# A change to a kernel

A Trainium2 kernel in Tile for eight cores. Each change is traced through the code before it is run; then its result is given, and at the end why.

## The inputs

From the reference program:

~~~python
kernel_name = 'mk_seq_preln_d1_jaxref_r2_58f5d5'
~~~

The reference program's inputs, by name, type and shape, before any split over the cores:

~~~text
L0_attn_hidden_states: bfloat16 [4, 1024, 1024]
L0_attn_Wq: bfloat16 [1024, 1024]
L0_attn_bq: bfloat16 [1024]
L0_attn_Wk: bfloat16 [1024, 1024]
L0_attn_bk: bfloat16 [1024]
L0_attn_Wv: bfloat16 [1024, 1024]
L0_attn_bv: bfloat16 [1024]
L0_ffn_weight: bfloat16 [1024, 1024]
L0_ffn_scale_weight: bfloat16 [1024]
L0_ffn_bias: bfloat16 [1024]
~~~

## The kernel

This version passes the check below.

~~~python
import concourse.bass as bass
from concourse import mybir
from concourse.masks import make_identity
from concourse.kernels.custom_comms.mesh import (
    tile_mesh_allgather_device,
    tile_mesh_alltoall_device,
)
F32 = mybir.dt.float32
BF = mybir.dt.bfloat16
ALU = mybir.AluOpType
ACT = mybir.ActivationFunctionType
AX = mybir.AxisListType
GROUP = [list(range(8))]
HEADS = ("core_b", "hbm")
def input_shard_spec():
    return {
        "L0_attn_hidden_states": ("core_a", None, None),
        "L0_attn_Wq": (None, HEADS),
        "L0_attn_Wk": (None, HEADS),
        "L0_attn_Wv": (None, HEADS),
        "L0_attn_bq": (HEADS,),
        "L0_attn_bk": (HEADS,),
        "L0_attn_bv": (HEADS,),
    }
def kernel(tc, ins, outs):
    nc = tc.nc
    x = ins["L0_attn_hidden_states"]
    out = outs[0]
    P = 128
    with (
        tc.sbuf_pool(name="const", bufs=1) as cp,
        tc.sbuf_pool(name="work", bufs=1) as wp,
        tc.sbuf_pool(name="stream", bufs=3) as sp,
        tc.psum_pool(name="psum", bufs=2) as pp,
        tc.tile_pool(name="dram", bufs=1, space=bass.MemoryType.DRAM) as dp,
    ):
        def ps(tag, shape, dt, bufs):
            return pp.tile(shape, dt, name=tag, tag=tag, bufs=bufs)
        ident = cp.tile([P, P], BF, name="ident")
        make_identity(nc, ident[:])
        strip = cp.tile([P, 64], BF, name="strip")
        nc.vector.memset(strip[:], 0.0)
        for s in range(2):
            nc.vector.memset(strip[64 * s : 64 * s + 64, 31 + s : 32 + s], 1.0)
        pfx = cp.tile([32, 32], BF, name="pfx")
        nc.vector.memset(pfx[:], 0.0)
        for c in (8, 16, 24):
            nc.vector.tensor_tensor(pfx[:, c:32], pfx[:, c:32], ident[0:32, 0 : 32 - c], op=ALU.add)
        forced = cp.tile([32, 256], F32, name="forced")
        nc.vector.memset(forced[:], 0.0)
        nc.vector.memset(forced[:, 255:256], 1.0)
        nc.vector.memset(forced[0:24, 255:256], 0.0)
        nc.vector.memset(forced[0:8, 0:1], 1.0)
        iota1 = cp.tile([P, 64], BF, name="iota1")
        nc.gpsimd.iota(iota1[:], pattern=[[1, 64]], base=1, channel_multiplier=0,
                       allow_small_or_imprecise_dtypes=True)
        mhalf = cp.tile([P, 8], F32, name="mhalf")
        nc.vector.memset(mhalf[:], -0.5)
        W = {}
        for k in "qkv":
            W[k] = cp.tile([P, 8, 256], BF, name="w" + k)
        def load_w(k):
            nc.scalar.dma_start(out=W[k][:], in_=ins["L0_attn_W" + k].rearrange("(a p) c -> p a c", p=P))
        def load_x(p, t):
            xx = sp.tile([P, 1024], BF, name="xt", tag="xt", bufs=4)
            nc.sync.dma_start(out=xx[:], in_=x[p, t * P : (t + 1) * P, :])
            return xx
        xt0 = [load_x(0, t) for t in range(4)]
        load_w("q")
        brow = cp.tile([P, 2, 2], BF, name="brow")
        with nc.allow_non_contiguous_dma(reason="small bias columns"):
            nc.scalar.dma_start(out=brow[:, 0, :], in_=ins["L0_attn_bq"].rearrange("(m p) -> p m", p=P))
            nc.scalar.dma_start(out=brow[:, 1, :], in_=ins["L0_attn_bk"].rearrange("(m p) -> p m", p=P))
        bcol = cp.tile([P, 2, 2], F32, name="bcol")
        nc.vector.tensor_copy(bcol[:], brow[:])
        load_w("k")
        load_w("v")
        pid = nc.sync.partition_id()
        col0 = (pid % 4) * 256
        bvb = cp.tile([P, 256], BF, name="bvb")
        fbb = cp.tile([P, 1024], BF, name="fbb")
        scl_b = cp.tile([P, 8], BF, name="scl_b")
        scl = cp.tile([P, 8], F32, name="scl")
        def layer_norm(src, dst):
            st = sp.tile([P, 2, 6], F32, name="st")
            for c in range(2):
                nc.vector.bn_stats(st[:, c, :], src[:, c * 512 : (c + 1) * 512])
            mv = sp.tile([P, 2], F32, name="mv")
            nc.vector.bn_aggr(mv[:], st[:])
            rs2 = sp.tile([P, 1], F32, name="rs2")
            nc.vector.tensor_scalar(mv[:, 1:2], mv[:, 1:2], 1e-5, None, op0=ALU.add)
            nc.gpsimd.tensor_tensor(rs2[:], mv[:, 1:2], mhalf[:, 0:1], op=ALU.pow)
            nc.vector.tensor_scalar(dst, src, mv[:, 0:1], rs2[:, 0:1], op0=ALU.subtract, op1=ALU.mult)
        def transpose8(src, dst3, eng):
            tp = ps("tp", [P, 8, P], BF, 2)
            for a in range(8):
                nc.tensor.transpose(tp[:, a, :], src[:, a * P : (a + 1) * P], ident[:])
            if eng == 0:
                nc.vector.tensor_copy(dst3, tp[:])
            else:
                nc.scalar.copy(dst3, tp[:])
        pts = [cp.tile([P, 8, 256], BF, name=f"pt{i}") for i in range(2)]
        for t in pts:
            nc.gpsimd.memset(t[64:128, 0, 0:128], 0.0)
            nc.gpsimd.memset(t[0:64, 0, 128:256], 0.0)
        QA = cp.tile([65, 4, 1024], BF, name="QA")
        KA = cp.tile([65, 4, 1024], BF, name="KA")
        nc.gpsimd.memset(KA[64:65, :, :], 1.0)
        VAs = [cp.tile([P, 8, 4, 65], BF, name=f"VA{i}") for i in range(2)]
        for t in VAs:
            nc.gpsimd.memset(t[:, :, :, 64:65], 1.0)
        gblk = [cp.tile([P, P], BF, name=f"gblk{i}") for i in range(2)]
        for t in gblk:
            nc.gpsimd.memset(t[:], 0.0)
        def vkeys(j):
            return slice(j * P - 64, j * P + 64)
        def big(name):
            return sp.tile([P, 8, 1024], BF, name=name, tag="big", bufs=2)
        xnT = [None, None]
        QT = [wp.tile([P, 2, 1024], BF, name=f"QT{i}") for i in range(2)]
        KT = [wp.tile([P, 2, 1024], BF, name=f"KT{i}") for i in range(2)]
        ul = [wp.tile([P, 8, 256], BF, name=f"ul{i}") for i in range(2)]
        q2s = [None, None]
        nmx = [wp.tile([P, 4, 8], BF, name=f"nmx{i}") for i in range(2)]
        def ln_x(p):
            xnT[p] = big(f"xnT{p}")
            for t in range(8):
                xx = xt0[t] if p == 0 and t < 4 else load_x(p, t)
                xn = sp.tile([P, 1024], BF, name="xn", tag="xn", bufs=2)
                layer_norm(xx[:], xn[:])
                transpose8(xn[:], xnT[p][:, :, t * P : (t + 1) * P], 1)
                yield
        def proj(p, k, bi, dst, halves=(0, 1)):
            for n in halves:
                for m in range(2):
                    acc = ps("mm", [P, 512], F32, 2)
                    for a in range(8):
                        nc.tensor.matmul(acc[:], W[k][:, a, m * P : (m + 1) * P],
                                         xnT[p][:, a, n * 512 : (n + 1) * 512], start=a == 0, stop=a == 7)
                    d = slice(n * 512, (n + 1) * 512)
                    nc.scalar.activation(dst[:, m, d], acc[:], ACT.Identity, bias=bcol[:, bi, m : m + 1])
                    if k == "q":
                        nc.scalar.activation(q2s[p][:, m, d], acc[:], ACT.Square, bias=bcol[:, bi, m : m + 1])
                    yield
        def alloc_q2(p):
            q2s[p] = sp.tile([P, 2, 1024], BF, name="q2", tag="t4", bufs=3)
        def do_q(p, halves=(0, 1)):
            return proj(p, "q", 0, QT[p], halves)
        def qa(p):
            for s in range(2):
                nc.sync.dma_start(out=QA[0:64, s::2, :], in_=QT[p][64 * s : 64 * s + 64, :, :])
        def do_k(p):
            return proj(p, "k", 1, KT[p])
        def ka(p):
            for s in range(2):
                nc.sync.dma_start(out=KA[0:64, s::2, :], in_=KT[p][64 * s : 64 * s + 64, :, :])
        def do_v(p):
            for j in range(8):
                acc = ps("mm", [P, 512], F32, 2)
                for a in range(8):
                    if j == 0:
                        for s in range(2):
                            nc.tensor.matmul(acc[64 * s : 64 * s + 64, 0:256], xnT[p][:, a, 960 * s : 960 * s + 64],
                                             W["v"][:, a, :], start=a == 0, stop=a == 7)
                    else:
                        nc.tensor.matmul(acc[:, 0:256], xnT[p][:, a, vkeys(j)], W["v"][:, a, :],
                                         start=a == 0, stop=a == 7)
                nc.scalar.copy(VAs[p][:, j, :, 0:64], acc[:, 0:256].rearrange("p (h d) -> p h d", d=64))
                yield
        def pass1(p):
            for m in range(2):
                for i in range(4):
                    accs = [ps("sc", [P, 512], F32, 2), ps("gs", [P, 512], F32, 2)]
                    for bb in range(2):
                        b = 2 * i + bb
                        for s in range(2):
                            q = QT[p][64 * s : 64 * s + 64, m, b * P : (b + 1) * P]
                            o = accs[s][:, bb * 256 : (bb + 1) * 256]
                            kk = KT[p][64 * s : 64 * s + 64, m, :]
                            if b == 0:
                                nc.tensor.matmul(o[:, 64:256], q, kk[:, 0:192], start=True, stop=True)
                                nc.tensor.matmul(o[:, 0:64], q, kk[:, 0:64], start=True, stop=True)
                            elif b == 7:
                                nc.tensor.matmul(o[:, 0:192], q, kk[:, 832:1024], start=True, stop=True)
                                nc.tensor.matmul(o[:, 192:256], q, kk[:, 960:1024], start=True, stop=True)
                            else:
                                nc.tensor.matmul(o, q, kk[:, b * P - 64 : b * P + 192], start=True, stop=True)
                    for s in range(2):
                        nc.vector.tensor_reduce(nmx[p][:, 2 * m + s, 2 * i : 2 * i + 2],
                                                accs[s][:].rearrange("p (b k) -> p b k", k=256),
                                                axis=AX.X, op=ALU.max, negate=True)
                    yield
                maxrow(p, m)
        def maxrow(p, m):
            tpm = ps("tp", [P, 8, P], BF, 2)
            nc.tensor.transpose(tpm[0:16, 0, :], nmx[p][:, 2 * m : 2 * m + 2, :].rearrange("p h b -> p (h b)"),
                                ident[:])
            nmT = sp.tile([16, P], BF, name="nmT", bufs=4)
            nc.vector.tensor_copy(nmT[:], tpm[0:16, 0, :])
            nmTs[p, m] = nmT
        nmTs = {}
        def put_max(p):
            for m in range(2):
                nc.sync.dma_start(out=QA[64:65, 2 * m : 2 * m + 2, :].rearrange("o h (b q) -> o (h b) q", q=P),
                                  in_=nmTs[p, m][:])
        def pass2(p):
            VA = VAs[p]
            for h in range(4):
                pt = pts[h % 2]
                for i in range(4):
                    acc = ps("sc", [P, 512], F32, 2)
                    for jj in range(2):
                        j = 2 * i + jj
                        o = acc[:, jj * 256 : (jj + 1) * 256]
                        if j == 0:
                            for s in range(2):
                                nc.tensor.matmul(o[64 * s : 64 * s + 64, s * P : (s + 1) * P],
                                                 KA[:, h, 960 * s : 960 * s + 64], QA[:, h, 896 * s : 896 * s + P],
                                                 start=True, stop=True)
                        else:
                            nc.tensor.matmul(o, KA[:, h, vkeys(j)], QA[:, h, (j - 1) * P : (j + 1) * P],
                                             start=True, stop=True)
                    if i == 0:
                        nc.scalar.activation(pt[0:64, 0, 0:128], acc[0:64, 0:128], ACT.Exp, scale=0.125)
                        nc.scalar.activation(pt[64:128, 0, 128:256], acc[64:128, 128:256], ACT.Exp, scale=0.125)
                        nc.scalar.activation(pt[:, 1, :], acc[:, 256:512], ACT.Exp, scale=0.125)
                    else:
                        nc.scalar.activation(pt[:, 2 * i : 2 * i + 2, :].rearrange("p a k -> p (a k)"), acc[:],
                                             ACT.Exp, scale=0.125)
                    if i % 2:
                        yield
                for i in range(2):
                    pvb = ps("mm", [P, 512], F32, 2)
                    pv = pvb[:, 0:260].rearrange("p (b d) -> p b d", d=65)
                    for bb in range(4):
                        b = 4 * i + bb
                        nc.tensor.matmul(pv[:, bb, :], pt[:, b, (0 if b == 0 else 128) : (128 if b == 0 else 256)],
                                         VA[:, b, h, :], start=True, stop=False)
                        j = (b + 1) % 8
                        hs = 128 if b == 7 else 0
                        nc.tensor.matmul(pv[:, bb, :], pt[:, j, hs : hs + 128], VA[:, j, h, :], start=False, stop=True)
                    rv = sp.tile([P, 4, 1], F32, name="rv")
                    nc.vector.reciprocal(rv[:], pv[:, :, 64:65])
                    nc.vector.tensor_tensor(rv[:], rv[:], nmk[:, p, 4 * i : 4 * i + 4, h], op=ALU.mult)
                    nc.vector.tensor_tensor(ul[p][:, 4 * i : 4 * i + 4, h * 64 : h * 64 + 64], pv[:, :, 0:64],
                                            rv[:].to_broadcast([P, 4, 64]), op=ALU.mult)
                    yield
                if h % 2:
                    hs = slice((h // 2) * P, (h // 2 + 1) * P)
                    nc.gpsimd.tensor_tensor(ul[p][:, :, hs], ul[p][:, :, hs], xs[p][:, :, hs], op=ALU.add)
        def norms():
            n2 = wp.tile([32, 256], F32, name="n2")
            acc = ps("mm", [P, 512], F32, 2)
            k = 0
            for p in range(2):
                for m in range(2):
                    for c in range(4):
                        o = 8 * c + 4 * p + 2 * m
                        nc.tensor.matmul(acc[0:32, 0:256], strip[:, 31 - o : 63 - o],
                                         q2s[p][:, m, c * 256 : (c + 1) * 256], start=k == 0, stop=k == 15)
                        k += 1
            nc.scalar.copy(n2[:], acc[0:32, 0:256])
            return n2
        cdram = dp.tile([32, 64], F32, name="cdram")
        rkT = wp.tile([P, 2, 8, 4, 1], BF, name="rkT")
        nmk = wp.tile([P, 2, 8, 4, 1], F32, name="nmk")
        def topk(n2):
            nw = [wp.tile([32, 256], F32, name=f"nw{i}") for i in range(2)]
            def rounds(src, dst):
                for r in range(8):
                    nc.vector.max(dst[:, r * 8 : r * 8 + 8], src[:])
                    if r < 7:
                        nc.vector.match_replace(nw[r % 2][:], dst[:, r * 8 : r * 8 + 8], src[:], -1.0)
                        src = nw[r % 2]
                    yield
            c64 = wp.tile([32, 64], F32, name="c64")
            yield from rounds(n2, c64)
            nc.sync.dma_start(out=cdram[:], in_=c64[:])
            cand = wp.tile([32, 256], F32, name="cand")
            for c in range(4):
                (nc.sync if c % 2 else nc.scalar).dma_start(
                    out=cand[8 * c : 8 * c + 8, :].rearrange("r (c k) -> r c k", k=64),
                    in_=cdram[:].rearrange("(c r) k -> r c k", r=8))
            for _ in range(9):
                yield
            m8 = wp.tile([32, 64], F32, name="m8")
            yield from rounds(cand, m8)
            mask = nw[0]
            nc.vector.scalar_tensor_tensor(mask[:], n2[:], m8[:, 61:62], forced[:], op0=ALU.is_ge, op1=ALU.max)
            rank = nw[1]
            nc.vector.tensor_tensor_scan(rank[:], mask[:], mask[:], 0.0, op0=ALU.add, op1=ALU.max)
            cnt = wp.tile([32, 1], BF, name="cnt")
            nc.vector.tensor_copy(cnt[:], rank[:, 255:256])
            acc = ps("mm", [P, 512], F32, 2)
            nc.tensor.matmul(acc[0:32, 0:1], pfx[:], cnt[:], start=True, stop=True)
            off = wp.tile([32, 1], F32, name="off")
            nc.vector.tensor_copy(off[:], acc[0:32, 0:1])
            nc.vector.scalar_tensor_tensor(rank[:], rank[:], off[:, 0:1], mask[:], op0=ALU.add, op1=ALU.mult)
            rk = wp.tile([32, 256], BF, name="rk")
            nc.vector.scalar_tensor_tensor(rk[:], rank[:], 64.0, rank[:], op0=ALU.is_le, op1=ALU.mult)
            tpr = ps("tp", [P, 8, P], BF, 2)
            for f in range(2):
                nc.tensor.transpose(tpr[:, f, 0:32], rk[:, f * P : (f + 1) * P], ident[0:32, 0:32])
            for p in range(2):
                nc.vector.tensor_copy(rkT[:, p, :, :, 0].rearrange("q (c f) h -> q f c h", f=2),
                                      tpr[:, 0:2, 0:32].rearrange("q f (c u h) -> q u f c h", u=2, h=4)[:, p])
            nc.vector.tensor_scalar(nmk[:], rkT[:], 0.0, None, op0=ALU.is_equal)
            yield
        Ss = [wp.tile([P, 8, 4, 64], BF, name=f"S{p}") for p in range(2)]
        def onehot(p):
            for b in range(8):
                nc.vector.tensor_tensor(Ss[p][:, b], rkT[:, p, b].to_broadcast([P, 4, 64]),
                                        iota1[:].unsqueeze(1).to_broadcast([P, 4, 64]), op=ALU.is_equal)
        STs = {}
        def qtok(p, m):
            tpq = ps("tp", [P, 8, P], BF, 2)
            for b in range(8):
                nc.tensor.transpose(tpq[:, b, :], QT[p][:, m, b * P : (b + 1) * P], ident[:])
            Qk = sp.tile([P, 8, P], BF, name="Qk", bufs=2)
            nc.scalar.copy(Qk[:], tpq[:])
            return Qk
        def global_a(p, m):
            S = Ss[p]
            Qk = qtok(p, m)
            yield
            qg = ps("mm", [P, 512], F32, 2)
            for b in range(8):
                nc.tensor.matmul(qg[:, 0:128], Qk[:, b, :],
                                 S[:, b, 2 * m : 2 * m + 2, :].rearrange("p h g -> p (h g)"),
                                 start=b == 0, stop=b == 7)
            QgT = sp.tile([P, 64], BF, name="QgT", bufs=2)
            for s in range(2):
                nc.vector.tensor_copy(QgT[64 * s : 64 * s + 64, :], qg[64 * s : 64 * s + 64, 64 * s : 64 * s + 64])
            yield
            gm = sp.tile([P, 2], F32, name="gm", bufs=2)
            accs = []
            for n in range(2):
                acc = ps("gs", [P, 512], F32, 2)
                accs.append(acc)
                for s in range(2):
                    hp = slice(64 * s, 64 * s + 64)
                    nc.tensor.matmul(acc[hp, :], QgT[hp, :], KT[p][hp, m, n * 512 : (n + 1) * 512],
                                     start=True, stop=True)
                nc.vector.tensor_reduce(gm[:, n : n + 1], acc[:], axis=AX.X, op=ALU.max)
            gn = sp.tile([P, 1], F32, name="gn", bufs=2)
            nc.vector.tensor_scalar(gn[:], gm[:, 0:1], gm[:, 1:2], -0.125, op0=ALU.max, op1=ALU.mult)
            yield
            tps = ps("tp", [P, 8, P], BF, 2)
            for b in range(8):
                nc.tensor.transpose(tps[:, b, :], S[:, b, 2 * m : 2 * m + 2, :].rearrange("p h g -> p (h g)"),
                                    ident[:])
            ST = sp.tile([P, 8, P], BF, name="ST", bufs=4)
            nc.scalar.copy(ST[:], tps[:])
            yield
            Pg = sp.tile([P, 1024], BF, name="Pg", bufs=2)
            gs = sp.tile([P, 2], F32, name="gs", bufs=2)
            for n in range(2):
                nc.scalar.activation(Pg[:, n * 512 : (n + 1) * 512], accs[n][:], ACT.Exp, bias=gn[:, 0:1],
                                     scale=0.125, accum_out=gs[:, n : n + 1])
            gt = sp.tile([P, 1], F32, name="gt", bufs=2)
            nc.vector.tensor_tensor(gt[:], gs[:, 0:1], gs[:, 1:2], op=ALU.add)
            gr = sp.tile([P, 1], F32, name="gr", bufs=2)
            nc.vector.reciprocal(gr[:], gt[:])
            yield
            tpg = ps("tp", [P, 8, P], BF, 2)
            for j in range(8):
                if j == 0:
                    for s in range(2):
                        nc.tensor.transpose(tpg[64 * s : 64 * s + 64, 0, :], Pg[:, 960 * s : 960 * s + 64], ident[:])
                else:
                    nc.tensor.transpose(tpg[:, j, :], Pg[:, vkeys(j)], ident[:])
            PgT = sp.tile([P, 8, P], BF, name="PgT", bufs=2)
            nc.vector.tensor_copy(PgT[:], tpg[:])
            yield
            gc = ps("mm", [P, 512], F32, 2)
            for j in range(8):
                nc.tensor.matmul(gc[:, 0:128].rearrange("p (h d) -> p h d", d=64), PgT[:, j, :],
                                 VAs[p][:, j, 2 * m : 2 * m + 2, 0:64], start=j == 0, stop=j == 7)
            gb2 = gblk2[p][m]
            for s in range(2):
                hp = slice(64 * s, 64 * s + 64)
                nc.vector.tensor_scalar(gb2[hp, hp], gc[hp, hp], gr[hp, :], None, op0=ALU.mult)
            STs[p, m] = (ST, gb2)
            yield
        gblk2 = [gblk, [cp.tile([P, P], BF, name=f"gblkb{i}") for i in range(2)]]
        for t in gblk2[1]:
            nc.gpsimd.memset(t[:], 0.0)
        xs = [wp.tile([P, 8, 256], BF, name=f"xs{p}") for p in range(2)]
        def load_xs(p):
            nc.sync.dma_start(out=xs[p][:], in_=x[p].rearrange("(b t) c -> t b c", t=P)[:, :, bass.ds(col0, 256)])
        def addb(p):
            for b in range(0, 8, 2):
                nc.gpsimd.tensor_tensor(xs[p][:, b : b + 2], xs[p][:, b : b + 2],
                                        bvb[:].unsqueeze(1).to_broadcast([P, 2, 256]), op=ALU.add)
                yield
        rcvs = [None, None]
        def combine(p):
            snd = sp.tile([P, 8, 256], BF, name="snd", tag="snd", bufs=2)
            for m in range(2):
                for i in range(2):
                    bs = slice(4 * i, 4 * i + 4)
                    ST, gb2 = STs[p, m]
                    sc = ps("mm", [P, 512], F32, 2)
                    for bb in range(4):
                        nc.tensor.matmul(sc[:, bb * P : (bb + 1) * P], ST[:, 4 * i + bb, :], gb2[:],
                                         start=True, stop=True)
                    nc.vector.tensor_tensor(snd[:, bs, m * P : (m + 1) * P],
                                            sc[:].rearrange("p (b f) -> p b f", f=P),
                                            ul[p][:, bs, m * P : (m + 1) * P], op=ALU.add)
            rcv = sp.tile([P, 8, 256], BF, name="rcv", tag="rcv", bufs=2)
            tile_mesh_alltoall_device(tc, rcv[:], snd[:], replica_groups=GROUP)
            rcvs[p] = rcv
        def prep_w():
            for o in range(8):
                wn = sp.tile([P, 1024], BF, name="wn", tag="wn", bufs=2)
                nc.scalar.dma_start(out=wn[:], in_=ins["L0_ffn_weight"][o * P : (o + 1) * P, :])
                nc.gpsimd.tensor_scalar(wn[:], wn[:], scl[:, o : o + 1], 0.0, op0=ALU.mult, op1=ALU.add)
                transpose8(wn[:], wT[:, :, o * P : (o + 1) * P], 1)
                yield
        def ffn(p):
            rcv = rcvs[p]
            for j in range(2):
                x1 = rcv[:, 4 * j : 4 * j + 4, :].rearrange("p r f -> p (r f)")
                xn2 = sp.tile([P, 1024], BF, name="xn2", bufs=1)
                layer_norm(x1, xn2[:])
                x2T = sp.tile([P, 8, P], BF, name="x2T", bufs=2)
                yield
                transpose8(xn2[:], x2T[:], 1)
                x1b = sp.tile([P, 1024], F32, name="x1b", tag="t4", bufs=3)
                nc.gpsimd.tensor_tensor(x1b[:], x1, fbb[:], op=ALU.add)
                ob = sp.tile([P, 1024], BF, name="ob", bufs=2)
                for hf in range(2):
                    acc = ps("mm", [P, 512], F32, 2)
                    hs = slice(hf * 512, (hf + 1) * 512)
                    for a in range(8):
                        nc.tensor.matmul(acc[:], x2T[:, a, :], wT[:, a, hs], start=a == 0, stop=a == 7)
                    nc.vector.tensor_tensor(ob[:, hs], acc[:], x1b[:, hs], op=ALU.add)
                    yield
                every = big("every")
                tile_mesh_allgather_device(tc, every[:], ob[:], "R P F -> S P R F", replica_groups=GROUP)
                nc.sync.dma_start(out=out[2 * j + p].rearrange("(r t) c -> t r c", t=P), in_=every[:])
                yield
        def run(*gens):
            gens = [iter(g) for g in gens]
            while gens:
                for g in list(gens):
                    if next(g, END) is END:
                        gens.remove(g)
        def chain(*gens):
            for g in gens:
                yield from g
        def call(f, *a):
            f(*a)
            yield
        END = object()
        def late_loads():
            with nc.allow_non_contiguous_dma(reason="scale columns"):
                nc.scalar.dma_start(out=scl_b[:], in_=ins["L0_ffn_scale_weight"].rearrange("(a p) -> p a", p=P))
            nc.scalar.dma_start(out=bvb[:], in_=ins["L0_attn_bv"][:].partition_broadcast(P))
            nc.scalar.dma_start(out=fbb[:], in_=ins["L0_ffn_bias"][:].partition_broadcast(P))
        with tc.manual_schedule(engines={mybir.EngineType.Pool, mybir.EngineType.SP}):
            g = ln_x(0)
            alloc_q2(0)
            for _ in range(4):
                next(g)
            run(g, chain(do_q(0, (0,))))
            run(do_q(0, (1,)))
            qa(0)
            late_loads()
            run(ln_x(1), chain(do_k(0), call(ka, 0), do_v(0)))
            alloc_q2(1)
            run(do_q(1))
            n2 = norms()
            nc.vector.tensor_copy(scl[:], scl_b[:])
            for p in range(2):
                load_xs(p)
            wT = big("wT")
            run(topk(n2), chain(pass1(0), call(put_max, 0), pass1(1)), chain(do_k(1), do_v(1)),
                chain(addb(0), addb(1), prep_w()))
            for p in range(2):
                onehot(p)
            run(pass2(0), global_a(0, 0), global_a(0, 1))
            qa(1)
            ka(1)
            put_max(1)
            combine(0)
            run(pass2(1), global_a(1, 0), global_a(1, 1))
            run(ffn(0), call(combine, 1))
            run(ffn(1))
~~~

## The check

Each version is built for the chip and then run in the instruction-level simulator with its race detector on. The run must end, and the outputs must be finite and agree with the reference within bounds. A version can fail by a data race, a semaphore race, a deadlock, NaN or inf, wrong values, a read of memory that it has not written, or a refusal by the build. The simulator fills memory that was never written with NaN and refuses most reads of bytes that still belong to an earlier tile. Tile gives a tile its slot at its first write; tiles of one tag take their slots in the order in which the code first writes them, while other ready work may be reordered; a deadlock over slots is found when the kernel is built.

## Change 1, to the kernel above

~~~diff
--- before.py
+++ after.py
@@ -1,9 +1,11 @@
 import concourse.bass as bass
 from concourse import mybir
 from concourse.masks import make_identity
-from concourse.kernels.custom_comms.mesh import (
-    tile_mesh_allgather_device,
-    tile_mesh_alltoall_device,
+from concourse.kernels.custom_comms.mesh import tile_mesh_alltoall_device
+from concourse.libnrt import (
+    PhysicalAddress,
+    get_dma_mask_from_physical,
+    logical_to_physical_core_id,
 )
 F32 = mybir.dt.float32
 BF = mybir.dt.bfloat16
@@ -103,8 +105,9 @@
         for t in pts:
             nc.gpsimd.memset(t[64:128, 0, 0:128], 0.0)
             nc.gpsimd.memset(t[0:64, 0, 128:256], 0.0)
-        QA = cp.tile([65, 4, 1024], BF, name="QA")
-        KA = cp.tile([65, 4, 1024], BF, name="KA")
+        QK = sp.tile([P, 8, 1024], BF, name="QK", tag="big", bufs=3)
+        QA = QK[0:65, 0:4, :]
+        KA = QK[0:65, 4:8, :]
         nc.gpsimd.memset(KA[64:65, :, :], 1.0)
         VAs = [cp.tile([P, 8, 4, 65], BF, name=f"VA{i}") for i in range(2)]
         for t in VAs:
@@ -115,7 +118,7 @@
         def vkeys(j):
             return slice(j * P - 64, j * P + 64)
         def big(name):
-            return sp.tile([P, 8, 1024], BF, name=name, tag="big", bufs=2)
+            return sp.tile([P, 8, 1024], BF, name=name, tag="big", bufs=3)
         xnT = [None, None]
         QT = [wp.tile([P, 2, 1024], BF, name=f"QT{i}") for i in range(2)]
         KT = [wp.tile([P, 2, 1024], BF, name=f"KT{i}") for i in range(2)]
@@ -436,10 +439,36 @@
                         nc.tensor.matmul(acc[:], x2T[:, a, :], wT[:, a, hs], start=a == 0, stop=a == 7)
                     nc.vector.tensor_tensor(ob[:, hs], acc[:], x1b[:, hs], op=ALU.add)
                     yield
-                every = big("every")
-                tile_mesh_allgather_device(tc, every[:], ob[:], "R P F -> S P R F", replica_groups=GROUP)
-                nc.sync.dma_start(out=out[2 * j + p].rearrange("(r t) c -> t r c", t=P), in_=every[:])
-                yield
+                obs[p, j] = ob
+                yield
+        obs = {}
+        def gather(jobs):
+            everys = {}
+            for p, j in jobs:
+                everys[p, j] = big("every")
+            with tc.collective(replica_groups=GROUP, shared_outs=[e[:] for e in everys.values()], sems=len(jobs),
+                               alternate_barrier_sems=True) as tcc:
+                for arm in tc.SwitchCoreId([mybir.EngineType.Pool, mybir.EngineType.SP], n=128):
+                    r = arm.logical % 8
+                    root = arm.logical - r
+                    dst = logical_to_physical_core_id(root)
+                    if r:
+                        pa = PhysicalAddress.from_phys(dst)
+                        mask = get_dma_mask_from_physical(int(arm) % 128, dst)
+                        for k, pj in enumerate(jobs):
+                            tcc.remote_dma(everys[pj][:, r, :], obs[pj][:], remote_sem=tcc.sems[k], pid=pa.pnc,
+                                           routing_id=pa.rid, dma_engine_mask=mask)
+                    else:
+                        tcc.wait_entry_barrier(synchronizes=[])
+                        inc = 0
+                        for o in range(1, 8):
+                            src = logical_to_physical_core_id(root + o)
+                            inc += bin(get_dma_mask_from_physical(src, dst)).count("1")
+                        for k, (p, j) in enumerate(jobs):
+                            nc.sync.dma_start(out=out[2 * j + p][0:P, :], in_=obs[p, j][:])
+                            tcc.wait_inc(tcc.sems[k], inc, acquire=[everys[p, j][:]])
+                            nc.sync.dma_start(out=out[2 * j + p][P:, :].rearrange("(r t) c -> t r c", t=P),
+                                              in_=everys[p, j][:, 1:8, :])
         def run(*gens):
             gens = [iter(g) for g in gens]
             while gens:
@@ -486,4 +515,6 @@
             combine(0)
             run(pass2(1), global_a(1, 0), global_a(1, 1))
             run(ffn(0), call(combine, 1))
+            gather([(0, 0), (0, 1)])
             run(ffn(1))
+            gather([(1, 0), (1, 1)])
~~~

### Trace

1. Hunks in the diff's order.
   - Imports: `tile_mesh_allgather_device` goes; three `libnrt` helpers arrive.
   - `QA` and `KA`: two const tiles become views of one tile `QK`, `[P, 8, 1024]`, tag `big`, bufs 3.
   - `big()`: bufs 2 to 3.
   - `ffn`: the per-`j` allgather and store go; `obs[p, j] = ob` is recorded.
   - `gather`: new. Two `every` tiles, one collective with two semaphores, a switch over core ids, remote DMAs to the root, and stores to `out` by the root alone.
   - Schedule: `gather` follows `ffn(0)` and again `ffn(1)`.

2. Space. `QA` and `KA` each took 4·1024·2 = 8192 bytes per partition, 16384 in all. One more `big` slot is 8·1024·2 = 16384 bytes. The change is zero, so no total is needed.

3. The views. `QK[0:65, 0:4, :]` has shape [65, 4, 1024], the old shape of `QA`; `KA` takes indices 4 to 7.
   - `QA[0:64, s::2, :]` covers heads 0,2 or 1,3, matching `QT[p][64*s : 64*s+64]` of shape [64, 2, 1024].
   - `KA[64:65]` is set to 1.0 by `nc.gpsimd.memset(KA[64:65, :, :], 1.0)`. `QA[64:65]` comes from `put_max`, and rows 0 to 63 from `qa` and `ka`.
   - The matmul reads `KA[:, h, ...]`, 65 partitions, all written. Rows 65 to 127 are never read.
   - Both operands still start at partition 0.

4. Does the first-write order of tag `big` hold up? First writes in code order are `QK` (the memset), `xnT0` (transpose copy in `ln_x(0)`), `xnT1`, `wT`, then the `every` tiles.
   - Slots: QK=0, xnT0=1, xnT1=2.
   - `wT` needs a free slot. `xnT0` is last read in `do_v(0)`, inside an earlier `run`; slot 1 comes free without waiting on anything later.
   - While `do_v(1)` still reads slot 2, `prep_w` fills slot 1.
   - First gather: `every(0,0)` and `every(0,1)` need two slots. `xnT1` ended with `do_v(1)`. `QK` is last read in `pass2(1)`, emitted before `run(ffn(0), call(combine, 1))`. Both are free.
   - Second gather: `wT` is last read in `ffn(1)`, emitted before it, and the other two slots belong to the first pair. Those end with the root's store or the peer's send in the first gather, which is emitted before. No later instruction is needed for the release.

5. `ob`, bufs=2. `ffn(0)` now writes two and holds both until `gather([(0,0),(0,1)])`. That gather stands before `ffn(1)`, whose third `ob` needs the first slot. Two live tiles fit two slots, and the reader of each precedes the next writer. The line `gather([(0, 0), (0, 1)])` between the runs secures this.

6. Indexing of the gathered data. Peer r writes `everys[pj][:, r, :]`, shape [128, 1024], from `obs[pj][:]`, shape [128, 1024].
   - The old form stored `every[t, r, c]` at row r·128+t.
   - Now the root stores rows 0 to 127 from its own `obs` and rows 128 to 1023 through `out[...][P:, :].rearrange("(r t) c -> t r c", t=P)`, shape [128, 7, 1024], from `everys[...][:, 1:8, :]`.
   - r=1 goes to row 128, r=4 to 512, r=7 to 896. These agree.
   - Plane 0 of `every` is never written and never read, so leftovers of `QK` or `xnT1` stay unread.
   - `out[2*j+p]` for the four pairs gives 0, 2, 1, 3: all blocks, each once.

7. Semaphore counts. Each peer issues one DMA per job with `mask`, and the root waits for `inc`.
   - `inc` sums the bits of `get_dma_mask_from_physical(src, dst)` for o=1..7; the peer's mask uses `int(arm) % 128` and the same `dst`. If `int(arm)` is the physical id beside `arm.logical`, both masks are equal core by core.
   - The Trainium skill says participating engines each post a +1, with the sequencer making up 16 for an ordinary HWDGE transfer. For a masked remote DMA it does not say, and the body of `remote_dma` is left out. The code's own count is one per mask bit.
   - Does one semaphore serve two in-flight groups? `tcc.sems[k]` separates the jobs. Within a job the root waits for the full sum of all seven, which no subset can reach.

8. Can a write from a peer land before the root's slot is free? The shared outputs are named in `shared_outs`, and the collective opens with an entry barrier. In the second gather the slots still feed the root's stores of the first. The root's entry signal must follow the release of those slots, since the tiles in `shared_outs` are the new holders. The code that raises the signal is left out. The root takes its own barrier count with `tcc.wait_entry_barrier(synchronizes=[])`; it sends nothing, so it needs no ordering of tiles there.

9. Do barrier counts of successive collectives mix? A fast peer may finish gather 1 without hearing from anyone and signal gather 2 early, while a slow peer still waits in gather 1. `alternate_barrier_sems=True` puts the two on different semaphores. Could gather 2 collide with `combine(1)`, two back? Sending data in gather 2 needs `ffn(1)`, hence `rcvs[1]` from all cores, and the signal itself needs free slots. Those free after gather 1's sends, which follow gather 1's full barrier, which every core joins after `combine(1)` on the in-order Pool schedule. No overlap follows from the printed lines.

10. Hang over issue order. SP and Pool are held to code order. The root's SP blocks in `wait_inc` until peers finish `ffn(0)`. Peers need the root's part of `combine(0)` and the entry signal, both issued earlier. `combine(1)` sits after the first yield of `ffn(0)` on every core alike. On peers the Pool work of `ffn(1)` follows their sends. No cycle closes.

11. Read and acquire at the root. `tcc.wait_inc(..., acquire=[everys[p, j][:]])` stands before the store of `everys[p, j]`, on the same tile and job. The store of `obs[p, j]` is an ordinary tracked read after `nc.vector.tensor_tensor(ob[:, hs], ...)`.

12. Only the root writes `out`. In the earlier version every core stored it whole. If the check read `out` from another core, it would find unwritten memory. Which core's `out` is compared is not printed. The change drops seven copies on purpose, which fits a check reading the first core, but no line proves it.

13. Weighing. Space, slots, shapes, row order and counts agree. The riskiest access is the peers' second write into slots the root was storing from; `shared_outs=[e[:] for e in everys.values()]` with the entry barrier closes it. The remaining doubt is the unseen choice of compared `out` and the remote increment count. The forecast is a pass.

Verdict before the run: it passes the check (chance of passing: 70 in 100).

### Result

The version passed the check.

## Why change 1 passed

A near version deadlocked:

~~~text
concourse.bass_interp.DeadlockException: Deadlock detected!
Tile every_2091 (needed by I-2094, InstRemoteDMABroadcastHostgenTriggerAnt from kernel.py::448) is waiting for a slot of tag 'big' of pool 'stream' (bufs=2); all of that tag's slots are held by every_2090, wT_787.
If the tiles on a line above must be live at the same time, raise bufs= for their tag or give some of them another tag.
Core 0, ins I-2095, InstRegisterAlu from kernel.py::448 deadlocked waiting for instruction I-2094, InstRemoteDMABroadcastHostgenTriggerAnt from kernel.py::448 to start in instruction I-2095
[cut]
~~~

From that version to this one:

~~~diff
--- before.py
+++ after.py
@@ -106,6 +106,7 @@
             nc.gpsimd.memset(t[64:128, 0, 0:128], 0.0)
             nc.gpsimd.memset(t[0:64, 0, 128:256], 0.0)
-        QA = cp.tile([65, 4, 1024], BF, name="QA")
-        KA = cp.tile([65, 4, 1024], BF, name="KA")
+        QK = sp.tile([P, 8, 1024], BF, name="QK", tag="big", bufs=3)
+        QA = QK[0:65, 0:4, :]
+        KA = QK[0:65, 4:8, :]
         nc.gpsimd.memset(KA[64:65, :, :], 1.0)
         VAs = [cp.tile([P, 8, 4, 65], BF, name=f"VA{i}") for i in range(2)]
@@ -118,5 +119,5 @@
             return slice(j * P - 64, j * P + 64)
         def big(name):
-            return sp.tile([P, 8, 1024], BF, name=name, tag="big", bufs=2)
+            return sp.tile([P, 8, 1024], BF, name=name, tag="big", bufs=3)
         xnT = [None, None]
         QT = [wp.tile([P, 2, 1024], BF, name=f"QT{i}") for i in range(2)]
@@ -459,4 +460,5 @@
                                            routing_id=pa.rid, dma_engine_mask=mask)
                     else:
+                        tcc.wait_entry_barrier(synchronizes=[])
                         inc = 0
                         for o in range(1, 8):
~~~

The place that could most easily have broken is the number of live `big` tiles at `gather([(0, 0), (0, 1)])`. It writes two `every` tiles in one collective while `wT`, filled by `prep_w`, is still read by `ffn(1)` after it. That is three live tiles.

The near version had `bufs=2`. Its message names exactly this: `every_2091`, needed by I-2094, waits for a slot of tag `big`, and both slots are held by `every_2090` and `wT_787`. It is the first gather: the second stands after the last read of `wT`, so there that slot would come free. `wT` cannot be freed before `ffn(1)`, whose Pool work is held in code order behind the gather, so the wait never ends.

Here `big` has `bufs=3`. The third slot starts as `QK`, whose views `QA` and `KA` are last read in `pass2(1)`, before the gather; `xnT1` ended with `do_v(1)`. So two slots come free without any later instruction. The slot costs 16384 bytes, which the two 8192-byte const tiles gave up.

The deciding rule, from the message and the check's slot rule: tiles of one tag that are live together need as many slots. The added `tcc.wait_entry_barrier(synchronizes=[])` is not named by the message; no run of the three slots without it is shown. In the starting kernel each step wrote one `every` and stored it, so `wT` plus one fitted two slots.

On a chip. No chip run of this version is shown, and a pass in the simulator leaves that open.

The trace in hindsight. The forecast was right. Step 4 decided it: it followed `QK`, `xnT0`, `xnT1`, `wT` and the `every` tiles through three slots and found two free at the first gather.

Step 10 is false in "The root's SP blocks in `wait_inc`": without `block_collective=True` that call only declares the count and holds no engine; the later store that reads `everys[p, j]` waits. The conclusion of no cycle stands.

Step 9 is false in "may finish gather 1 without hearing from anyone": by its own later words the sends of gather 1 follow the full entry barrier, so a peer must first have every core's signal. What it needs is only that a slow peer may still be in gather 1 then, and that stands.

Steps 7 and 8 rested on the left-out bodies of `remote_dma` and the entry signal, step 9 on unprinted barrier semaphores, and step 12 on which core's `out` is compared. The pass settles these doubts for the simulator only.

To carry over. When a change batches several gathers into one collective, count every tile of the tag that must be live there, including one that a later stage still reads, and check that each further slot's old tile has its last read before the batch.
